# Decoder of four attention kinds, routed perceptrons and a quantised feed-forward

A Trainium2 kernel in raw Bass, and a series of changes to it. Each change is traced through the code, then its result is given.

The kernel runs several attention stages (future, memory, offset and causal), perceptrons with a router, and a quantised feed-forward over 16 batches of 112 tokens. In `attention`, step n treats three batches at once: PE projects and scores batch n, transposes and mixes batch n - 1, and spreads denominators and projects the output of batch n - 2. PSUM banks 0 to 3 hold scores, 4 and 5 transposed tiles, 6 and 7 projection units; bank 7 also holds the mix, and bank 6 the denominators and the output. ACT takes exponentials and copies, the vector engine takes maxima, shifts and sums, GpSimd normalises `mixT`, and SP loads inputs into two slots chosen by batch parity. Counting semaphores order all of it: `start` adds `AHEAD * per`, and `after(n, k)` waits for increment k of batch n.

## The inputs

The reference program's inputs, by name, type and shape:

~~~text
x: float32 [16, 112, 256]
ctx_1024: float32 [16, 375, 256]
mask_Bx1x1xS2_bk0: bool [16, 1, 1, 375]
L0_attn_W_qkvf: float32 [1024, 256]
L0_attn_W_conv: float32 [16, 16, 4]
L0_attn_W_proj: float32 [256, 256]
L0_attn_W_ff1: float32 [256, 1024]
L0_attn_W_ff2: float32 [1024, 256]
L0_attn_ln1_g: float32 [256]
L0_attn_ln1_b: float32 [256]
L0_attn_ln2_g: float32 [256]
L0_attn_ln2_b: float32 [256]
L0_xattn_Wq: float32 [256, 256]
L0_xattn_bq: float32 [256]
L0_xattn_Wk: float32 [256, 256]
L0_xattn_bk: float32 [256]
L0_xattn_Wv: float32 [256, 256]
L0_xattn_bv: float32 [256]
L0_xattn_Wo: float32 [256, 256]
L0_xattn_bo: float32 [256]
L0_xattn_m_k: float32 [1, 64, 256]
L0_xattn_m_v: float32 [1, 64, 256]
L0_ffn_router_w: float32 [8, 256]
L0_ffn_w_fc: float32 [8, 1024, 256]
L0_ffn_w_proj: float32 [8, 256, 1024]
L0_ffn_shared_fc: float32 [1024, 256]
L0_ffn_shared_proj: float32 [256, 1024]
L1_attn_qkv_w: float32 [768, 256]
L1_attn_qkv_b: float32 [768]
L1_attn_out_w: float32 [256, 256]
L1_attn_out_b: float32 [256]
L1_attn_gate_w: float32 [256, 256]
L1_attn_gate_b: float32 [256]
L1_attn_pos_bias: float32 [40, 16]
L1_attn_scale_embed: float32 [40, 16]
L1_attn_if_gain: float32 [16]
L1_xattn_Wq: float32 [256, 256]
L1_xattn_bq: float32 [256]
L1_xattn_Wk: float32 [256, 256]
L1_xattn_bk: float32 [256]
L1_xattn_Wv: float32 [256, 256]
L1_xattn_bv: float32 [256]
L1_xattn_Wo: float32 [256, 256]
L1_xattn_bo: float32 [256]
L1_ffn_clip_x: float32 [1]
L1_ffn_clip_down: float32 [1]
L1_ffn_w_gate: float32 [704, 256]
L1_ffn_w_up: float32 [704, 256]
L1_ffn_w_down: float32 [256, 704]
~~~

## The kernel

This version passes the check below. Parts that the changes do not touch are left out, as marked.

~~~python
from contextlib import ExitStack
import numpy as np
import concourse.bass as bass
from concourse import mybir
F32 = mybir.dt.float32
BF16 = mybir.dt.bfloat16
U8 = mybir.dt.uint8
ALU = mybir.AluOpType
ACT = mybir.ActivationFunctionType
X = mybir.AxisListType.X
P = 128
NB, T, D = 16, 112, 256
C = D // P
TOK = NB * T
S2, MEM = 375, 64
H, HD = 16, 16
HG = 4
NG = H // HG
PADW = NG * P
FUT = 4
G = 448
GROUPS = TOK // G
DFF, E = 1024, 8
M8 = DFF // P
INTER = 704
KC = 110
NKEY = 4 * KC
NEG = -1e30
EPS = 1e-5
ROUND = 12582912.0
QMAX = 127.0
OFFSETS = [o for o in sorted(set(range(33)) | {48, 64, 96, 128, 192, 256, 384})]
# ... lines 33 to 47 left out
AHEAD = 4
# ... lines 49 to 51 left out
    def start(self, eng):
        eng.sem_inc(self.sem, AHEAD * self.per)
    def after(self, step, k=0):
        return self.sem, step.times(self.per, AHEAD * self.per + k + 1)
# ... lines 56 to 60 left out
    def after(self, step):
        half = At(step.const // 2, [(r, c // 2) for r, c in step.regs])
        return self.sem(step), half.times(16 * self.per, 16 * self.per)
# ... lines 64 to 80 left out
class Scope:
# ... lines 82 to 86 left out
    def __exit__(self, *e):
        self.stack.__exit__(*e)
        if self.sems:
            with self.nc.Block() as block:
                @block.gpsimd
                def _(pool):
                    for sem in self.sems:
                        pool.sem_clear(sem)
            for sem in self.sems:
                self.nc.release_semaphore(sem)
    def semaphore(self, name):
        self.sems.append(self.nc.alloc_semaphore(f"{self.stage}_{name}"))
        return self.sems[-1]
    def sb(self, name, shape, dt=F32):
        return self.stack.enter_context(self.nc.sbuf_tensor(f"{self.stage}_{name}", shape, dt))
    def counter(self, name, per):
        return Signal(self.semaphore(name), per)
    def loads(self, name, per):
        return Loads([self.semaphore(f"{name}_{w}") for w in ("even", "odd")], per)
    def chain(self, name):
        return Chain(self.semaphore(name))
    def block(self):
        return self.stack.enter_context(self.nc.Block())
class NormSignals:
    def __init__(self, nc):
        self.mean, self.centered, self.squared, self.var, self.logvar, self.rstd, self.normed, self.affined = (
            Signal(nc.alloc_semaphore(f"norm_{name}"), 1)
# ... lines 114 to 186 left out
def perceptrons(nc, stage, psum, hT, accT, w_up, w_down, func, combine=None):
    nx = w_up.shape[0]
    gelu = func == ACT.Gelu
    with Scope(nc, stage) as s:
# ... lines 191 to 269 left out
        def _(dve):
# ... lines 271 to 274 left out
            def step(n, x, u, g, weighted):
                t = bass.ds(g * G, G)
                if not gelu:
                    for m in range(M8):
                        dve.wait_ge(*act_done.after(n, m))
                        dve.wait_ge(*hidden_read.after(n - 1, m))
                        nc.vector.tensor_tensor(hidden[:, m], relu[:, m % 2], relu[:, m % 2], ALU.mult).then_inc(hidden_ready.sem, 1)
                dve.wait_ge(*hidden_read.after(n, M8 - 1))
                dve.wait_ge(*added.after(n - 1))
                both = psum[:, 4:4 + C, 0:G]
                if gelu:
                    nc.vector.tensor_tensor(accT[:, :, t], accT[:, :, t], both, ALU.add).then_inc(added.sem, 1)
                    return
                if weighted:
                    dve.wait_ge(*weighed.after(x))
                    w = weight[:, u, t].unsqueeze(1).broadcast_to([P, C, G])
                    nc.vector.tensor_tensor(part[:], both, w, ALU.mult).then_inc(part_ready.sem, 1)
                    dve.wait_ge(*part_ready.after(n))
                    nc.vector.tensor_tensor(accT[:, :, t], accT[:, :, t], part[:], ALU.add).then_inc(added.sem, 1)
                else:
                    nc.vector.tensor_tensor(accT[:, :, t], accT[:, :, t], both, ALU.add).then_inc(part_ready.sem, 1)
# ... lines 296 to 302 left out
        def _(dve):
            nc.vector.tensor_tensor(dst[:], dst[:], src[:], ALU.add)
class Units:
# ... lines 306 to 316 left out
    def start_reads(self, eng, which):
        for sig in {sig for name, (sig, _) in self.read.items() if self.reader[name] == which}:
            sig.start(eng)
    def after_made(self, name, n):
        return self.made.after(n, self.order[name])
    def after_read(self, name, n):
        sig, k = self.read[name]
        return sig.after(n, k)
    def bank_before(self, name):
        before = [u for u, b, _ in self.all[:self.order[name]] if b == self.bank[name]]
        return before[-1] if before else None
    def last_in(self, bank):
        return [u for u, b, _ in self.all if b == bank][-1]
UNITS = {
    "future": [("q", 6, "act"), ("k", 7, "act"), ("f", 6, "act"), ("v", 7, "act"), ("qm", 6, "act"),
               ("up0", 7, "act"), ("up1", 6, "act"), ("kf0", 7, "dve"), ("kf1", 6, "dve"),
               ("vf0", 7, "act"), ("vf1", 6, "act")],
    "memory": [("q", 6, "dve")] + [(f"k{g}", 7 - g % 2, "act") for g in range(NG)]
              + [(f"v{g}", 7 - g % 2, "dve") for g in range(4)],
    "offset": [("k", 6, "dve"), ("v", 7, "dve")],
    "causal": [("q", 6, "dve"), ("k", 7, "dve"), ("v", 6, "dve")],
}
def attention(nc, stage, kind, psum, const, w, hT, accT, ctxT=None, qT_all=None, gateT=None, skewed=None):
    memory, future, offset = kind == "memory", kind == "future", kind == "offset"
    NS = 8 if memory else NG
    NT = H if memory else NG
    KEYS = NKEY if memory else T
    KR = KC if memory else T
    CHUNKS = NKEY // KC if memory else 1
    NCTX = S2 if memory else T
    SPREAD_SLOT = 1
    OUT_SLOT = NS - 1 if not memory else 4
    scale = 1.0 if future or offset else HD ** -0.5
    ident, identb, maskb = const["ident"], const["identb"], const["maskb"]
    with Scope(nc, stage) as s:
        hb = s.sb("hb", [P, 2, C, T])
        ctx = s.sb("ctx", [P, 2, C, NCTX]) if ctxT is not None else None
        qT = s.sb("qT", [P, 2, NG, T])
        kT = s.sb("kT", [P, 2, NG, NCTX + MEM if memory else T])
        v = s.sb("v", [P, 2, CHUNKS, H, 32])
# ... lines 357 to 389 left out
        probs_ready = s.counter("probs_ready", NS)
        tile_turned = s.counter("tile_turned", NT)
        turned_act = s.counter("turned_copied_by_act", NT // 2)
        turned_dve = s.counter("turned_copied_by_dve", NT // 2)
        mixed_in = s.counter("mixed_in", NT)
        dve_step = s.counter("dve_step", 6) if future else s.counter("scaled", NS) if offset else None
        biased = s.counter("biased", NS) if offset else None
        mix_copied = s.counter("mix_copied", 1)
        spread = s.counter("denominators_spread", 1)
        logged = s.counter("denominators_logged", 1)
        inverted = s.counter("denominators_inverted", 1)
        normed = s.counter("mix_normed", 1)
        gated = s.counter("mix_gated", 1) if offset else normed
        projected = s.counter("projected", 1)
        added = s.counter("added", 1)
        max_with_future = s.counter("max_with_future", NS) if future else None
        fexp = s.counter("future_exps", 1) if future else None
        ready = s.chain("ready")
        with nc.Block() as block:
            @block.sync
            def _(sp):
                for x in names:
                    ready.inc(sp.dma_start(wt[x][:], w[x][0]), 16)
                if offset:
                    ready.inc(sp.dma_start(bias[:], skewed["bias"]), 16)
                if memory:
                    ready.inc(sp.dma_start(mk[:], w["m_k"][0]), 16)
                    ready.inc(sp.dma_start(mv[:], w["m_v"][0]), 16)
                sp.wait_ge(ready.sem, ready.n)
            @block.vector
            def _(dve):
                nc.vector.memset(v[:], 1.0)
                if future:
                    nc.vector.memset(fmix[:], 1.0)
                if memory:
                    nc.vector.memset(probs[:, :, :, NKEY - 1:NKEY], 0.0)
                    nc.vector.memset(mvs[:], 1.0)
# ... lines 427 to 429 left out
                def _(dve):
                    for u in range(2):
                        nc.vector.tensor_scalar(kT[:, u, :, S2:S2 + MEM], mk[:], HD ** 0.5, None, ALU.mult)
                    nc.vector.tensor_scalar(mvs[:, :, 0:HD], mv[:], MEM ** 0.5, None, ALU.mult)
            with nc.Block() as block:
                @block.sync
                def _(sp):
                    first = S2 - 3 * KC
                    for u in range(2):
                        ready.inc(sp.dma_start(v[first:first + MEM, u, 3], mvs[:]), 16)
                    sp.wait_ge(ready.sem, ready.n)
# ... lines 441 to 452 left out
        def _(sp):
            with sp.Fori(0, NB // 2) as i:
                for u in range(2):
                    n = At(u, [(i, 2)])
                    sp.wait_ge(*units.after_made(units.all[-1][0], n - 2))
                    sp.dma_start(hb[:, u], hT[:, :, tok(n)]).then_inc(inputs.sem(n), 16)
                    if ctxT is not None:
                        src = ctxT[bass.ds(n.times(1), 1)].rearrange("o (c p) s -> p (o c) s", p=P)[:, :, 0:NCTX]
                        sp.dma_start(ctx[:, u], src).then_inc(inputs.sem(n), 16)
                    if offset:
                        start = sp.snap(n.times(H * T * T, T - 1))
                        sp.wait_ge(*dve_step.after(n - 2, NS - 1))
                        src = bass.AP(skewed["dram"].tensor, start, [[T - 1, T], [T * T, H], [1, T]])
                        sp.dma_start(factor[:, u], src).then_inc(factors.sem(n), 16)
                        sp.dma_start(qT[:, u], qT_all[:, :, tok(n)]).then_inc(inputs.sem(n), 16)
        @block.tensor
        def _(pe):
# ... lines 470 to 476 left out
                mm.then_inc(units.made.sem, 1)
            def front(n):
                u = n.parity
                pe.wait_ge(*inputs.after(n))
                for name, b, _ in units.all:
                    before = units.bank_before(name)
                    if before:
                        pe.wait_ge(*units.after_read(before, n))
                    else:
                        pe.wait_ge(*units.after_read(units.last_in(b), n - 1))
                        pe.wait_ge(*(mix_copied.after(n - 2) if b == 7 else added.after(n - 3)))
                    out = psum[:, b]
                    if name in ("q", "k") and not (name == "k" and memory):
                        src = hb if name == "q" else src_kv
                        product([(out[:, g * T:(g + 1) * T],
                                           [(wt["w" + name][:, c, g * P:(g + 1) * P], src[:, u, c, 0:T]) for c in range(C)])
                                          for g in range(NG)])
                    elif memory and name[0] == "k":
                        g = int(name[1])
                        product([(out[:, 0:S2], [(wt["wk"][:, c, g * P:(g + 1) * P], ctx[:, u, c, :]) for c in range(C)]
# ... lines 497 to 508 left out
                    elif name[:2] == "up":
                        m = int(name[2])
                        if m == 0:
                            pe.wait_ge(*units.after_read("f", n))
                        product([(out[:, f * T:(f + 1) * T], [(wt["conv"][:, f, :], fT[:, u, m, :])]) for f in range(FUT)])
                    else:
                        if name == "kf0":
                            pe.wait_ge(*units.after_read("up1", n))
                        half = int(name[2])
                        wx = wt["wkm" if name[0] == "k" else "wv"]
                        product([(out[0:T, f * D:(f + 1) * D],
                                           [(upT[:, u, c, 2 * half + f, :], wx[:, c, :]) for c in range(C)]) for f in range(2)])
            def scores(n, j):
                u = n.parity
                if j == 0:
                    for name in ("q", "k", "k3"):
                        if name in units.reader:
                            pe.wait_ge(*units.after_read(name, n))
                if memory:
                    pe.wait_ge(*probs_ready.after(n if j >= 2 else n - 1, (j - 2) % NS))
                    for b, h in enumerate(slot_heads(j)):
                        r = 32 * (h % HG)
                        mm = nc.tensor.matmul(psum[0:T, 2 * (j % 2) + b, 0:S2 + MEM], qT[r:r + 32, u, h // HG, :], kT[r:r + 32, u, h // HG, :], start=True, stop=True)
                else:
                    pe.wait_ge(*(dve_step if offset else shifted).after(n - 1, j))
                    if not offset:
                        nc.tensor.matmul(psum[0:T, j, 0:G], identb[0:T, 0:T], maskb[:], start=True, stop=False, skip_group_check=True)
                    for c, h in enumerate(slot_heads(j)):
                        r = 32 * j
                        mm = nc.tensor.matmul(psum[0:T, j, c * T:(c + 1) * T], qT[r:r + 32, u, c, :], kT[r:r + 32, u, c, :],
                                              start=offset, stop=True, skip_group_check=not offset)
                mm.then_inc(scored.sem, 1)
            def turn(n, i):
                u = n.parity
                pe.wait_ge(*probs_ready.after(n, last_slot(i)))
                pe.wait_ge(*(turned_act if i % 2 == 0 else turned_dve).after(n if i >= 2 else n - 1, ((i - 2) % NT) // 2))
                for k, (h, c) in enumerate(turn_tiles(i)):
                    col = h if memory else i * NG + k
                    mm = nc.tensor.transpose(psum[0:KR, 4 + i % 2, k * T:(k + 1) * T], probs[:, u, col, c * KR:(c + 1) * KR], ident[0:T, 0:T])
                mm.then_inc(tile_turned.sem, 1)
            def mix(n, i, last):
                u = n.parity
                if i == 0:
                    for name in ("v", "v3"):
                        if name in units.reader:
                            pe.wait_ge(*units.after_read(name, n))
                    pe.wait_ge(*units.after_read(units.last_in(7), n if last else n + 1))
                    pe.wait_ge(*mix_copied.after(n - 1))
                    if future:
                        pe.wait_ge(*dve_step.after(n, 5))
                        for g in range(NG):
                            nc.tensor.matmul(psum[:, 7, g * T:(g + 1) * T], fmix[:, u, HG * g:HG * (g + 1)].rearrange("p h e -> p (h e)"),
                                             ident[0:T, 0:T], start=g == 0, stop=False, skip_group_check=True)
                wait_for = turned_act if i % 2 == 0 else turned_dve
                pe.wait_ge(*wait_for.after(n, i // 2))
                for k, (h, c) in enumerate(turn_tiles(i)):
# ... lines 565 to 567 left out
                mm.then_inc(mixed_in.sem, 1)
            def spread_denominators(n, last):
                pe.wait_ge(*units.after_read(units.last_in(6), At(NB - 1) if last else n + 2))
                pe.wait_ge(*added.after(n - 1))
                pe.wait_ge(*mix_copied.after(n))
                nc.tensor.matmul(psum[:, 6, 0:NG * T], const["spreader"][:], mixT[:, n.parity], start=True, stop=True).then_inc(spread.sem, 1)
            def output(n):
                pe.wait_ge(*gated.after(n))
                pe.wait_ge(*inverted.after(n))
                for m in range(C):
                    for g in range(NG):
                        mm = nc.tensor.matmul(psum[:, 6, m * T:(m + 1) * T], wt["wo"][:, g, m * P:(m + 1) * P], mixT[:, n.parity, g * T:(g + 1) * T],
                                              start=g == 0, stop=g == NG - 1)
                mm.then_inc(projected.sem, 1)
            def step(n, now=True, mid=True, end=True):
                if now:
                    front(n)
                for j in range(NS):
                    if end and j == SPREAD_SLOT:
                        spread_denominators(n - 2, not now)
                    if end and j == OUT_SLOT:
                        output(n - 2)
                    if mid:
                        for i in range(j * NT // NS, (j + 1) * NT // NS):
                            turn(n - 1, i)
                            if i >= 2:
                                mix(n - 1, i - 2, not now)
                    if now:
                        scores(n, j)
                if mid:
                    mix(n - 1, NT - 2, not now)
                    mix(n - 1, NT - 1, not now)
            batch_steps(pe, step)
        @block.scalar
        def _(act):
            units.start_reads(act, "act")
            for x in [probs_ready, turned_act, mix_copied, logged, inverted] + ([fexp] if future else []):
                x.start(act)
            nc.scalar.preload_act_table_set("natural_log_exp_and_others")
            def read(name, n, out, in_, **how):
                act.wait_ge(*units.after_made(name, n))
                nc.scalar.activation(out, in_, ACT.Identity if "bias" in how else ACT.Copy, **how).then_inc(units.read[name][0].sem, 1)
            def front(n):
                u = n.parity
                for name, b, eng in units.all:
                    if eng != "act":
# ... lines 614 to 625 left out
                    elif name == "f":
                        act.wait_ge(*units.after_made("vf1", n - 2))
                        read(name, n, fT[:, u], psum[:, b, 0:C * T].rearrange("p (c t) -> p c t", c=C))
                    elif name == "v":
                        act.wait_ge(*mixed_in.after(n - 2, NT - 1))
                        read(name, n, v[0:T, u, 0, :, 0:HD], psum[0:T, b, 0:D].rearrange("p (h d) -> p h d", h=H))
                    elif name == "qm":
                        act.wait_ge(*units.after_read("kf1", n - 2))
                        read(name, n, qm[:, u], psum[0:T, b, 0:D])
                    elif name[:2] == "up":
                        read(name, n, upT[:, u, int(name[2])], psum[:, b, 0:G].rearrange("p (f t) -> p f t", f=FUT))
                    else:
                        if name == "vf0":
                            act.wait_ge(*dve_step.after(n - 2, 4))
                        k = int(name[2])
                        read(name, n, vf[:, u, 2 * k:2 * k + 2], psum[0:T, b, :].rearrange("p (f d) -> p f d", f=2))
            def exps(n, j):
                u = n.parity
                if memory:
                    act.wait_ge(*shifted.after(n, j))
                    act.wait_ge(*tile_turned.after(n - 2, 2 * j + 1))
                    for b, h in enumerate(slot_heads(j)):
                        e = nc.scalar.activation(probs[:, u, h, 0:S2 + MEM], psum[0:T, 2 * (j % 2) + b, 0:S2 + MEM], ACT.Exp, bias=negmax[:, u, h:h + 1], scale=scale)
                else:
                    act.wait_ge(*shifted.after(n, j))
                    x = probs[:, u, j * NG:(j + 1) * NG, :]
                    e = nc.scalar.activation(x, x, ACT.Exp, scale=scale)
                e.then_inc(probs_ready.sem, 1)
            def copy_turned(n, i):
                act.wait_ge(*tile_turned.after(n, i))
                act.wait_ge(*mixed_in.after(n if i >= 4 else n - 1, (i - 4) % NT))
                nc.scalar.copy(turned[0:KR, i % 4], psum[0:KR, 4 + i % 2, 0:G].rearrange("p (k t) -> p k t", k=4)).then_inc(turned_act.sem, 1)
            def invert(n):
                u = n.parity
                act.wait_ge(*spread.after(n))
                act.wait_ge(*normed.after(n - 2))
                nc.scalar.activation(rden[:, u], psum[:, 6, 0:NG * T], ACT.Ln).then_inc(logged.sem, 1)
                act.wait_ge(*logged.after(n))
                nc.scalar.activation(rden[:, u], rden[:, u], ACT.Exp, scale=-1.0).then_inc(inverted.sem, 1)
            def step(n, now=True, mid=True, end=True):
                if now:
                    front(n)
                for j in range(NS):
                    if mid:
                        for i in range(j * NT // NS, (j + 1) * NT // NS):
                            if i % 2 == 0:
                                copy_turned(n - 1, i)
                    if end and j == SPREAD_SLOT:
                        invert(n - 2)
                    if now:
                        exps(n, j)
                if now and future:
                    act.wait_ge(*dve_step.after(n, 2))
                    act.wait_ge(*dve_step.after(n - 2, 4))
                    nc.scalar.activation(fprob[:, n.parity], fscore[:, n.parity], ACT.Exp).then_inc(fexp.sem, 1)
                if mid:
                    act.wait_ge(*mixed_in.after(n - 1, NT - 1))
                    act.wait_ge(*projected.after(n - 3))
                    nc.scalar.copy(mixT[:, (n - 1).parity], psum[:, 7, 0:NG * T]).then_inc(mix_copied.sem, 1)
            batch_steps(act, step)
        @block.vector
        def _(dve):
            units.start_reads(dve, "dve")
            for x in [maxed, shifted, turned_dve, added] + ([dve_step, max_with_future] if future else []) + ([dve_step, biased] if offset else []):
                x.start(dve)
            def read(name, n, out, in_, other, op=ALU.add):
                dve.wait_ge(*units.after_made(name, n))
                nc.vector.tensor_tensor(out, in_, other, op).then_inc(units.read[name][0].sem, 1)
            def front(n):
                u = n.parity
                for name, b, eng in units.all:
                    if eng != "dve":
                        continue
# ... lines 699 to 703 left out
                    elif name[0] == "v":
                        dve.wait_ge(*mixed_in.after(n - 2, NT - 1))
                        c = int(name[1]) if memory else 0
                        rows = min(KC, S2 - c * KC) if memory else T
                        read(name, n, v[0:rows, u, c, :, 0:HD], psum[0:rows, b, 0:D].rearrange("p (h d) -> p h d", h=H),
                             wt["bv"][0:rows, :].rearrange("p (h d) -> p h d", h=H))
                    else:
                        if name == "kf0":
                            dve.wait_ge(*units.after_read("qm", n))
                            dve.wait_ge(*dve_step.after(n - 1, 0))
                        k = int(name[2])
                        read(name, n, qk[:, 2 * k:2 * k + 2], psum[0:T, b, :].rearrange("p (f d) -> p f d", f=2),
                             qm[:, u].unsqueeze(1).broadcast_to([T, 2, D]), ALU.mult)
                if future:
                    dve.wait_ge(*units.after_read("kf1", n))
                    dve.wait_ge(*dve_step.after(n - 2, 2))
                    dve.wait_ge(*fexp.after(n - 2))
                    nc.vector.tensor_reduce(fscore[:, u], qk[:].rearrange("p f (h d) -> p f h d", d=HD), X, ALU.add).then_inc(dve_step.sem, 1)
                    dve.wait_ge(*dve_step.after(n, 0))
                    dve.wait_ge(*max_with_future.after(n - 2, NS - 1))
                    nc.vector.tensor_reduce(fmax[:, u], fscore[:, u].rearrange("p f h -> p h f"), X, ALU.max).then_inc(dve_step.sem, 1)
            def shift(n, j):
                u = n.parity
                dve.wait_ge(*scored.after(n, j))
                mx = heads_view(rowmax[:, u], j)
                if memory:
                    nc.vector.tensor_reduce(mx, psum[0:T, 2 * (j % 2):2 * (j % 2) + 2, 0:S2 + MEM], X, ALU.max).then_inc(maxed.sem, 1)
                    dve.wait_ge(*maxed.after(n, j))
                    dve.wait_ge(*probs_ready.after(n - 2, j))
                    nc.vector.tensor_scalar(heads_view(negmax[:, u], j), mx, -scale, None, ALU.mult).then_inc(shifted.sem, 1)
                    return
                x = probs[:, u, j * NG:(j + 1) * NG, :]
                src = psum[0:T, j, 0:G].rearrange("p (c s) -> p c s", c=NG)
                dve.wait_ge(*tile_turned.after(n - 2, j))
                if offset:
                    f = factor[:, u].rearrange("p (c j) s -> p j c s", j=HG)[:, j]
                    bj = bias[:].rearrange("p (c j) s -> p j c s", j=HG)[:, j]
                    if j == 0:
                        dve.wait_ge(*factors.after(n))
                    nc.vector.scalar_tensor_tensor(x, f, 1.0, src, ALU.add, ALU.mult).then_inc(dve_step.sem, 1)
                    dve.wait_ge(*dve_step.after(n, j))
                    nc.vector.scalar_tensor_tensor(x, x, HD ** -0.5, bj, ALU.mult, ALU.add).then_inc(biased.sem, 1)
                    dve.wait_ge(*biased.after(n, j))
                    src = x
                nc.vector.tensor_reduce(mx, src, X, ALU.max).then_inc(maxed.sem, 1)
                dve.wait_ge(*maxed.after(n, j))
                if future:
                    dve.wait_ge(*dve_step.after(n, 1))
                    nc.vector.tensor_tensor(mx, mx, heads_view(fmax[:, u], j), ALU.max).then_inc(max_with_future.sem, 1)
                    dve.wait_ge(*max_with_future.after(n, j))
                nc.vector.tensor_tensor(x, src, mx.unsqueeze(2).broadcast_to([T, NG, T]), ALU.subtract).then_inc(shifted.sem, 1)
            def copy_turned(n, i):
                dve.wait_ge(*tile_turned.after(n, i))
                dve.wait_ge(*mixed_in.after(n if i >= 4 else n - 1, (i - 4) % NT))
                nc.vector.tensor_copy(turned[0:KR, i % 4], psum[0:KR, 4 + i % 2, 0:G].rearrange("p (k t) -> p k t", k=4)).then_inc(turned_dve.sem, 1)
            def future_centered(n):
                u = n.parity
                dve.wait_ge(*max_with_future.after(n, NS - 1))
                nc.vector.tensor_tensor(fscore[:, u], fscore[:, u], rowmax[:, u].unsqueeze(1).broadcast_to([T, FUT, H]), ALU.subtract).then_inc(dve_step.sem, 1)
            def future_mix(n):
                u = n.parity
                dve.wait_ge(*fexp.after(n))
                dve.wait_ge(*units.after_read("vf1", n))
                dve.wait_ge(*dve_step.after(n - 1, 5))
                dve.wait_ge(*mixed_in.after(n - 2, 0))
                nc.vector.tensor_reduce(fmix[:, u, :, HD:HD + 1].rearrange("p h e -> p (h e)"), fprob[:, u].rearrange("p f h -> p h f"), X, ALU.add).then_inc(dve_step.sem, 1)
                w4 = weighted[:].rearrange("p f (h d) -> p (f h) d", d=HD)
                v4 = vf[:, u].rearrange("p f (h d) -> p (f h) d", d=HD)
                p4 = fprob[:, u].rearrange("p f h -> p (f h)").unsqueeze(2).broadcast_to([T, FUT * H, HD])
                nc.vector.tensor_tensor(w4, v4, p4, ALU.mult).then_inc(dve_step.sem, 1)
                dve.wait_ge(*dve_step.after(n, 4))
                nc.vector.tensor_reduce(fmix[:, u, :, 0:HD], weighted[:].rearrange("p f (h d) -> p h d f", d=HD), X, ALU.add).then_inc(dve_step.sem, 1)
            def add_output(n):
                dve.wait_ge(*projected.after(n))
                out = psum[:, 6, 0:C * T].rearrange("p (c t) -> p c t", c=C)
                if future:
                    nc.vector.tensor_tensor(accT[:, :, tok(n)], accT[:, :, tok(n)], out, ALU.add).then_inc(added.sem, 1)
                    return
                for c in range(C):
                    a = nc.vector.scalar_tensor_tensor(accT[:, c, tok(n)], out[:, c], wt["bo"][:, c:c + 1], accT[:, c, tok(n)], ALU.add, ALU.add)
                a.then_inc(added.sem, 1)
            def step(n, now=True, mid=True, end=True):
                if now:
                    front(n)
                for j in range(NS):
                    if mid:
                        for i in range(j * NT // NS, (j + 1) * NT // NS):
                            if i % 2:
                                copy_turned(n - 1, i)
                    if end and j == OUT_SLOT:
                        add_output(n - 2)
                    if now:
                        shift(n, j)
                if now and future:
                    future_centered(n)
                if now and future:
                    future_mix(n)
            batch_steps(dve, step)
        @block.gpsimd
        def _(pool):
            normed.start(pool)
            if offset:
                gated.start(pool)
            def normalise(n):
                u = n.parity
                pool.wait_ge(*inverted.after(n))
                nc.gpsimd.tensor_tensor(mixT[:, u], mixT[:, u], rden[:, u], ALU.mult).then_inc(normed.sem, 1)
                if offset:
                    pool.wait_ge(*normed.after(n))
                    m = mixT[:, u].rearrange("p (g t) -> p g t", g=NG)
                    nc.gpsimd.tensor_tensor(m, m, gateT[:, :, tok(n)], ALU.mult).then_inc(gated.sem, 1)
            with pool.Fori(0, NB // 2) as i:
                for u in range(2):
                    normalise(At(u, [(i, 2)]))
def offset_factors(nc, psum, w, hT, qT_all, gateT, skewed):
    with Scope(nc, "prep") as s:
        names = ("wq", "bq", "gate_w", "gate_b", "gain", "rel")
        wt = {x: s.sb(x, list(w[x][1])) for x in names}
        loaded = s.chain("weights_loaded")
        with nc.Block() as block:
            @block.sync
            def _(sp):
                for x in names:
                    loaded.inc(sp.dma_start(wt[x][:], w[x][0]), 16)
                sp.wait_ge(loaded.sem, loaded.n)
# ... lines 829 to 832 left out
        with nc.Block() as block:
# ... lines 834 to 849 left out
            def _(act):
                gate_read.start(act)
                nc.scalar.preload_act_table(ACT.Sigmoid)
                with act.Fori(0, GROUPS) as g:
                    n, t = At(0, [(g, 1)]), bass.ds(g * G, G)
                    for k in range(NG):
                        act.wait_ge(*made.after(n, NG + k))
                        nc.scalar.activation(gateT[:, k, t], psum[:, NG + k, 0:G], ACT.Sigmoid, bias=wt["gate_b"][:, k:k + 1]).then_inc(gate_read.sem, 1)
            @block.vector
            def _(dve):
                q_read.start(dve)
                gained.start(dve)
                with dve.Fori(0, GROUPS) as g:
# ... lines 863 to 866 left out
                    for k in range(NG):
                        dve.wait_ge(*gate_read.after(n, k))
                        nc.vector.tensor_scalar(gateT[:, k, t], gateT[:, k, t], wt["gain"][:, k:k + 1], None, ALU.mult).then_inc(gained.sem, 1)
        qb = s.sb("qb", [P, 2, NG, T])
        rows = s.sb("rows", [T, 2, H, T])
# ... lines 872 to 880 left out
        def head_rows(u, j):
            return rows[:, u].rearrange("p (c j) s -> p j c s", j=HG)[:, j]
        def bank(u, j):
            return psum[0:T, 4 * u + j, 0:G]
        @block.sync
        def _(sp):
            for pair in batches(sp):
                for n in pair:
                    sp.wait_ge(*product.after(n - 2, NG - 1))
                    sp.dma_start(qb[:, n.parity], qT_all[:, :, tok(n)]).then_inc(queries.sem(n), 16)
                for n in pair:
                    start = sp.snap(n.times(H * T * T))
                    sp.wait_ge(*even.after(n, NG // 2 - 1))
                    sp.wait_ge(*odd.after(n, NG // 2 - 1))
                    dst = bass.AP(skewed.tensor, start, [[T, T], [T * T, H], [1, T]])
                    sp.dma_start(dst, rows[:, n.parity]).then_inc(stored.sem(n), 16)
            for n in (At(NB - 2), At(NB - 1)):
                sp.wait_ge(*stored.after(n))
# ... lines 899 to 915 left out
        def _(act):
            even.start(act)
            for pair in batches(act):
                for n in pair:
                    wait_stored(act, n)
                    for j in (0, 2):
                        act.wait_ge(*product.after(n, j))
                        nc.scalar.copy(head_rows(n.parity, j), bank(n.parity, j).rearrange("p (c s) -> p c s", c=NG)).then_inc(even.sem, 1)
        @block.vector
        def _(dve):
            odd.start(dve)
            for pair in batches(dve):
                for n in pair:
                    wait_stored(dve, n)
                    for j in (1, 3):
                        dve.wait_ge(*product.after(n, j))
                        nc.vector.tensor_copy(head_rows(n.parity, j), bank(n.parity, j).rearrange("p (c s) -> p c s", c=NG)).then_inc(odd.sem, 1)
# ... lines 933 to 945 left out
        def _(sp):
            sp.dma_start(rw[:], w_router.rearrange("(c p) e -> p c e", p=P)).then_inc(loaded.sem, 16)
            sp.wait_ge(copied.sem, 1)
            sp.dma_start(combine.rearrange("e (b t) -> (e b) t", t=T), rowsE[:]).then_inc(stored.sem, 16)
            sp.wait_ge(stored.sem, 16)
        @block.tensor
        def _(pe):
            pe.wait_ge(loaded.sem, 16)
            for b in range(NB):
                for c in range(C):
                    mm = nc.tensor.matmul(psum[0:T, 0, b * E:(b + 1) * E], hT[:, c, b * T:(b + 1) * T], rw[:, c, :], start=c == 0, stop=c == C - 1)
            mm.then_inc(scored.sem, 1)
            pe.wait_ge(chain.sem, links)
            nc.tensor.transpose(psum[:, 1, 0:T], byexpert[:].rearrange("p e b -> p (e b)"), const["ident"][0:T, 0:T]).then_inc(turned.sem, 1)
        @block.scalar
        def _(act):
            act.wait_ge(chain.sem, 2)
            nc.scalar.activation(t["prob"][:], t["shifted"][:], ACT.Exp).then_inc(exped.sem, 1)
            act.wait_ge(turned.sem, 1)
            nc.scalar.copy(rowsE[:], psum[:, 1, 0:T]).then_inc(copied.sem, 1)
# ... lines 966 to 999 left out
def quantised(nc, psum, const, w, hT, accT):
    NT_, FULL, REST = 6, 4, 96
# ... lines 1002 to 1029 left out
            def _(sp):
                for dst, src in ((wg, w["gate"]), (wu, w["up"])):
                    ld.inc(sp.dma_start(dst[:, 0:FULL], src[0:FULL * P].rearrange("(m p) n -> p m n", p=P)), 16)
                    ld.inc(sp.dma_start(dst[0:REST, FULL:NT_], src[FULL * P:INTER].rearrange("(m p) n -> p m n", p=REST)), 16)
                ld.inc(sp.dma_start(wd[:], w["down"].rearrange("(c p) n -> p c n", p=P)), 16)
                ld.inc(sp.dma_start(clips[:, 0:1], w["clip_x"].unsqueeze(0).broadcast_to([P, 1])), 16)
                ld.inc(sp.dma_start(clips[:, 1:2], w["clip_down"].unsqueeze(0).broadcast_to([P, 1])), 16)
                sp.wait_ge(ld.sem, ld.n)
            @block.vector
            def _(dve):
                for x in (wmax, hmax):
                    nc.vector.memset(x[:], 1.0)
                nc.vector.memset(sc[:], 0.0)
# ... lines 1043 to 1069 left out
            def _(pool):
                pool.wait_ge(vx.sem, 1)
                nc.gpsimd.partition_all_reduce(sc[:, 1:2], sc[:, 0:1], P, bass.bass_isa.ReduceOp.max).then_inc(gx.sem, 1)
            @block.scalar
            def _(act):
                nc.scalar.activation(clip_sig[:], clips[:], ACT.Sigmoid).then_inc(ax.sem, 1)
                act.wait_ge(vx.sem, 4)
                for rows, a, col, (p, o, width) in pieces():
                    nc.scalar.activation(big[0:rows, p, o:o + width], a, ACT.Identity, bias=const["round"][0:rows, 0:1], scale=winv[0:rows, col:col + 1]).then_inc(ax.sem, 1)
# ... lines 1079 to 1095 left out
            def _(act):
                for k, (p, m, c, rows) in enumerate(turns):
                    act.wait_ge(tp.sem, k + 1)
                    src = psum[:, k % 8, :].bitcast(BF16)
                    if p < 2:
                        nc.scalar.copy((wgT, wuT)[p][:, c, first[m]:first[m] + rows], src[:, 0:rows]).then_inc(tr.sem, 1)
                    else:
                        nc.scalar.copy(wdT[0:rows, m, c * P:(c + 1) * P], src[0:rows, 0:P]).then_inc(tr.sem, 1)
# ... lines 1104 to 1132 left out
            def _(act):
                gated.start(act)
                nc.scalar.preload_act_table(ACT.Silu)
                with act.Fori(0, GROUPS) as g:
                    n = At(0, [(g, 1)])
                    for m, rows in tiles:
                        act.wait_ge(*up_made.after(n, 2 * m))
                        act.wait_ge(*joined.after(n if m >= 2 else n - 1, (m - 2) % NT_))
                        nc.scalar.activation(gates[0:rows, m % 2], psum[0:rows, 2 * (m % 3), 0:G], ACT.Silu, scale=both[0:rows, m:m + 1]).then_inc(gated.sem, 1)
# ... lines 1142 to 1157 left out
            def _(dve):
                def link(ins):
                    dve.wait_ge(hx.sem, hx.inc(ins))
                link(nc.vector.tensor_reduce(sc[:, 4:5], hmax[:], X, ALU.max))
                dve.wait_ge(hg.sem, 1)
                link(nc.vector.scalar_tensor_tensor(sc[:, 6:7], sc[:, 5:6], 1.0 / QMAX, clip_sig[:, 1:2], ALU.mult, ALU.mult))
                link(nc.vector.reciprocal(sc[:, 7:8], sc[:, 6:7]))
                link(nc.vector.tensor_scalar(outs[:], wscale[:, 2 * NT_:2 * NT_ + C], sc[:, 6:7], None, ALU.mult))
            @block.gpsimd
            def _(pool):
                pool.wait_ge(hx.sem, 1)
                nc.gpsimd.partition_all_reduce(sc[:, 5:6], sc[:, 4:5], P, bass.bass_isa.ReduceOp.max).then_inc(hg.sem, 1)
# ... lines 1170 to 1176 left out
        def _(act):
            scaled.start(act)
            with act.Fori(0, GROUPS) as g:
                n, t = At(0, [(g, 1)]), bass.ds(g * G, G)
                for m, rows in tiles:
                    nc.scalar.activation(h[0:rows, m, t], h[0:rows, m, t], ACT.Identity, bias=const["round"][0:rows, 0:1], scale=sc[0:rows, 7:8]).then_inc(scaled.sem, 1)
# ... lines 1183 to 1211 left out
def decoder(nc, a, out, stages=6):
    with ExitStack() as stack:
        def sb(name, shape, dt=F32):
            return stack.enter_context(nc.sbuf_tensor(name, shape, dt))
        psum = stack.enter_context(nc.psum_tensor("psum", [P, 8, 512], F32))
# ... lines 1217 to 1234 left out
        loaded = Chain(nc.alloc_semaphore("constants_loaded"))
        with nc.Block() as block:
            @block.sync
            def _(sp):
                for dst, src in ((xT[:], a["xT"].rearrange("(c p) t -> p c t", p=P)), (ident[:], a["ident"]), (spreader[:], a["spreader"]), (maskf[:], a["causal"]),
                                 (rank[:], a["rank"]), (rowf[:], a["maskrow"]), (ln1[:], a["ln1"]), (ln2[:], a["ln2"]),
                                 (flags[:], a["mask"])):
                    loaded.inc(sp.dma_start(dst, src), 16)
                sp.wait_ge(loaded.sem, loaded.n)
            @block.vector
            def _(dve):
                nc.vector.memset(averager[:], 1.0 / D)
                nc.vector.memset(eps[:], EPS)
                nc.vector.memset(rnd[:], ROUND)
        with nc.Block() as block:
            @block.vector
            def _(dve):
                nc.vector.tensor_copy(identb[:], ident[:])
                nc.vector.tensor_copy(maskb[:].rearrange("p (g s) -> p g s", g=HG), maskf[:].unsqueeze(1).broadcast_to([T, HG, T]))
                nc.vector.tensor_copy(maskrow[:], rowf[:])
                nc.vector.tensor_scalar(masked[:], flags[:].bitcast(U8), NEG, None, ALU.mult)
        ns = NormSignals(nc)
        def dram(name, shape):
            return nc.dram_tensor(name, shape, F32).ap()
# ... lines 1259 to 1266 left out
        with nc.sbuf_tensor("yT", [P, C, TOK], F32) as yT:
# ... lines 1268 to 1286 left out
        if stages > 3:
            layer_norm(nc, "n5", ns, psum, averager, xT, hT, eps)
            with nc.sbuf_tensor("qT_all", [P, NG, TOK], F32) as qT_all, nc.sbuf_tensor("gateT", [P, NG, TOK], F32) as gateT:
# ... lines 1290 to 1305 left out
        with nc.Block() as block:
            @block.sync
            def _(sp):
                done = Chain(nc.alloc_semaphore("stored"))
                done.inc(sp.dma_start(out.rearrange("(c p) t -> p c t", p=P), xT[:]), 16)
                sp.wait_ge(done.sem, done.n)
# ... lines 1312 to 1372 left out
def kernel(**inputs):
# ... lines 1374 to 1377 left out
    a = {k[3:]: nc.dram_tensor(k, v.shape, mybir.dt.from_np(v.dtype), kind="ExternalInput").ap() for k, v in fed.items()}
    out = nc.dram_tensor("out_xT", (D, TOK), F32, kind="ExternalOutput").ap()
# ... lines 1380 to 1383 left out
~~~

## The check

Each version is built for the chip and then run in the instruction-level simulator with its race detector on. The run must end, and the outputs must be finite and agree with the reference within bounds. A version can fail by a data race (a PSUM bank conflict among them), a semaphore race, a deadlock, NaN or inf, wrong values, a read of memory that it has not written, or a refusal by the build. The simulator fills memory that was never written with NaN and refuses most reads of bytes that still belong to an earlier tile.

## Change 1, to the kernel above

~~~diff
--- before.py
+++ after.py
@@ -326,15 +326,15 @@
         before = [u for u, b, _ in self.all[:self.order[name]] if b == self.bank[name]]
         return before[-1] if before else None
     def last_in(self, bank):
-        return [u for u, b, _ in self.all if b == bank][-1]
+        return ([None] + [u for u, b, _ in self.all if b == bank])[-1]
 UNITS = {
-    "future": [("q", 6, "act"), ("k", 7, "act"), ("f", 6, "act"), ("v", 7, "act"), ("qm", 6, "act"),
-               ("up0", 7, "act"), ("up1", 6, "act"), ("kf0", 7, "dve"), ("kf1", 6, "dve"),
-               ("vf0", 7, "act"), ("vf1", 6, "act")],
-    "memory": [("q", 6, "dve")] + [(f"k{g}", 7 - g % 2, "act") for g in range(NG)]
-              + [(f"v{g}", 7 - g % 2, "dve") for g in range(4)],
-    "offset": [("k", 6, "dve"), ("v", 7, "dve")],
-    "causal": [("q", 6, "dve"), ("k", 7, "dve"), ("v", 6, "dve")],
+    "future": [("q", 6, "act"), ("f", 4, "act"), ("k", 5, "act"), ("qm", 6, "act"), ("up0", 4, "act"),
+               ("up1", 5, "act"), ("v", 6, "act"), ("kf0", 4, "dve"), ("kf1", 5, "dve"),
+               ("vf0", 6, "act"), ("vf1", 4, "act")],
+    "memory": [("q", 6, "dve"), ("k0", 4, "act"), ("k1", 5, "act"), ("k2", 6, "act"), ("k3", 4, "act"),
+               ("v0", 5, "dve"), ("v1", 6, "dve"), ("v2", 4, "dve"), ("v3", 5, "dve")],
+    "offset": [("k", 6, "dve"), ("v", 4, "dve")],
+    "causal": [("q", 6, "dve"), ("k", 4, "dve"), ("v", 5, "dve")],
 }
 def attention(nc, stage, kind, psum, const, w, hT, accT, ctxT=None, qT_all=None, gateT=None, skewed=None):
     memory, future, offset = kind == "memory", kind == "future", kind == "offset"
@@ -344,7 +344,6 @@
     KR = KC if memory else T
     CHUNKS = NKEY // KC if memory else 1
     NCTX = S2 if memory else T
-    SPREAD_SLOT = 1
     OUT_SLOT = NS - 1 if not memory else 4
     scale = 1.0 if future or offset else HD ** -0.5
     ident, identb, maskb = const["ident"], const["identb"], const["maskb"]
@@ -484,7 +483,7 @@
                         pe.wait_ge(*units.after_read(before, n))
                     else:
                         pe.wait_ge(*units.after_read(units.last_in(b), n - 1))
-                        pe.wait_ge(*(mix_copied.after(n - 2) if b == 7 else added.after(n - 3)))
+                        pe.wait_ge(*(added.after(n - 3) if b == 6 else (turned_act if b == 4 else turned_dve).after(n - 2, NT // 2 - 1)))
                     out = psum[:, b]
                     if name in ("q", "k") and not (name == "k" and memory):
                         src = hb if name == "q" else src_kv
@@ -538,21 +537,22 @@
                         mm = nc.tensor.matmul(psum[0:T, j, c * T:(c + 1) * T], qT[r:r + 32, u, c, :], kT[r:r + 32, u, c, :],
                                               start=offset, stop=True, skip_group_check=not offset)
                 mm.then_inc(scored.sem, 1)
-            def turn(n, i):
+            def turn(n, i, last):
                 u = n.parity
+                if i < 2 and not last and units.last_in(4 + i):
+                    pe.wait_ge(*units.after_read(units.last_in(4 + i), n + 1))
                 pe.wait_ge(*probs_ready.after(n, last_slot(i)))
                 pe.wait_ge(*(turned_act if i % 2 == 0 else turned_dve).after(n if i >= 2 else n - 1, ((i - 2) % NT) // 2))
                 for k, (h, c) in enumerate(turn_tiles(i)):
                     col = h if memory else i * NG + k
                     mm = nc.tensor.transpose(psum[0:KR, 4 + i % 2, k * T:(k + 1) * T], probs[:, u, col, c * KR:(c + 1) * KR], ident[0:T, 0:T])
                 mm.then_inc(tile_turned.sem, 1)
-            def mix(n, i, last):
+            def mix(n, i):
                 u = n.parity
                 if i == 0:
                     for name in ("v", "v3"):
                         if name in units.reader:
                             pe.wait_ge(*units.after_read(name, n))
-                    pe.wait_ge(*units.after_read(units.last_in(7), n if last else n + 1))
                     pe.wait_ge(*mix_copied.after(n - 1))
                     if future:
                         pe.wait_ge(*dve_step.after(n, 5))
@@ -583,20 +583,20 @@
                 if now:
                     front(n)
                 for j in range(NS):
-                    if end and j == SPREAD_SLOT:
+                    if now:
+                        scores(n, j)
+                    if end and j == 0:
                         spread_denominators(n - 2, not now)
                     if end and j == OUT_SLOT:
                         output(n - 2)
                     if mid:
                         for i in range(j * NT // NS, (j + 1) * NT // NS):
-                            turn(n - 1, i)
+                            turn(n - 1, i, not now)
                             if i >= 2:
-                                mix(n - 1, i - 2, not now)
-                    if now:
-                        scores(n, j)
+                                mix(n - 1, i - 2)
                 if mid:
-                    mix(n - 1, NT - 2, not now)
-                    mix(n - 1, NT - 1, not now)
+                    mix(n - 1, NT - 2)
+                    mix(n - 1, NT - 1)
             batch_steps(pe, step)
         @block.scalar
         def _(act):
@@ -670,10 +670,10 @@
                         for i in range(j * NT // NS, (j + 1) * NT // NS):
                             if i % 2 == 0:
                                 copy_turned(n - 1, i)
-                    if end and j == SPREAD_SLOT:
-                        invert(n - 2)
                     if now:
                         exps(n, j)
+                    if end and j == 0:
+                        invert(n - 2)
                 if now and future:
                     act.wait_ge(*dve_step.after(n, 2))
                     act.wait_ge(*dve_step.after(n - 2, 4))
@@ -786,14 +786,14 @@
                 if now:
                     front(n)
                 for j in range(NS):
+                    if now:
+                        shift(n, j)
                     if mid:
                         for i in range(j * NT // NS, (j + 1) * NT // NS):
                             if i % 2:
                                 copy_turned(n - 1, i)
                     if end and j == OUT_SLOT:
                         add_output(n - 2)
-                    if now:
-                        shift(n, j)
                 if now and future:
                     future_centered(n)
                 if now and future:
~~~

The change moves projection units from bank 7 to banks 4 and 5, adapts the waits in `front`, `turn` and `mix`, and reorders the slot work on three engines. Two things are to be checked: whether units and transposed tiles overwrite each other in banks 4 and 5 only after the earlier contents are read, and whether the new slot orders leave no cycle of waits.

Tile i goes to bank `4 + i % 2`; ACT copies even tiles and the vector engine odd ones, NT // 2 each. In `front(n)` the first unit of bank 4 or 5 waits for index `NT // 2 - 1` of batch n - 2, its last tile there, and for the previous batch's last unit; later units wait for `units.after_read(before, n)`. Conversely, `turn` of batch n - 1 with i < 2 waits for batch n's last unit in its bank, and tile i waits for tile i - 2. The offset kind has no unit in bank 5, so nothing is skipped there. Bank 7 holds only mixes, guarded by `mix_copied.after(n - 1)`.

In slot j PE issues `scores(n, j)` first, and the vector engine runs `shift(n, j)` first. ACT's `copy_turned` then `exps(n, j)` need, beyond earlier work, only this slot's turn and shift; PE asks for that `probs_ready` two slots later (memory) or in the next step. The spread in slot 0 needs the fronts and step n - 1. `invert` follows it, ahead of `output` in slot 3 or 4. Every wait is fed by earlier work.

Verdict: it passes the check.

Result: the version passed the check.

## Change 2, to the kernel above

~~~diff
--- before.py
+++ after.py
@@ -686,7 +686,7 @@
         @block.vector
         def _(dve):
             units.start_reads(dve, "dve")
-            for x in [maxed, shifted, turned_dve, added] + ([dve_step, max_with_future] if future else []) + ([dve_step, biased] if offset else []):
+            for x in [maxed, shifted, turned_dve, inverted, normed, added] + ([dve_step, max_with_future] if future else []) + ([dve_step, biased, gated] if offset else []):
                 x.start(dve)
             def read(name, n, out, in_, other, op=ALU.add):
                 dve.wait_ge(*units.after_made(name, n))
~~~

The change adds `inverted` and `normed`, and for the offset kind `gated`, to the counters that the vector engine starts. Two things are to be checked: whether the total starting value of each of these counters agrees with the `AHEAD` that `after` assumes, and whether the waits on `inverted`, `normed` and `gated` still order the accesses to `rden` and `mixT`.

`inverted` has `per` 1, so one `start` adds 4. ACT's list still contains `inverted`, and the vector engine now adds another 4, which makes 8. `normed` is started by GpSimd and again by the vector engine, also 8, and in the offset kind so is `gated`. `after(n)` asks for n + 5, which assumes a start of 4; with 8, batches 0 to 3 are granted before any instruction has incremented the counter.

GpSimd's `normalise` has one wait before its multiply, `pool.wait_ge(*inverted.after(n))`, which asks for 5 in batch 0. It passes as soon as both starts have run. The multiply reads `mixT[:, u]`, whose first writer is ACT's `nc.scalar.copy(mixT[:, (n - 1).parity], psum[:, 7, 0:NG * T])` at the end of step 1, after all mixing of batch 0. No other line holds GpSimd back, so it reads `mixT` before anything was written there. `gated` also releases `output` too early, but `output(0)` follows a spread that waits for `mix_copied`, so GpSimd's read is met first.

Verdict: it reads memory that it has not written, or goes out of bounds.

Result: the version read memory that it had not written, or went out of bounds.

~~~text
RuntimeError: Attempt to read data for sbuf tensor a0_mixT (id: 39) accessed memory that's uninitialized
~~~

## Change 3, to the kernel above

~~~diff
--- before.py
+++ after.py
@@ -484,7 +484,7 @@
                         pe.wait_ge(*units.after_read(before, n))
                     else:
                         pe.wait_ge(*units.after_read(units.last_in(b), n - 1))
-                        pe.wait_ge(*(mix_copied.after(n - 2) if b == 7 else added.after(n - 3)))
+                        pe.wait_ge(*(added.after(n - 3) if b == 6 else (turned_act if b == 4 else turned_dve).after(n - 2, NT // 2 - 1)))
                     out = psum[:, b]
                     if name in ("q", "k") and not (name == "k" and memory):
                         src = hb if name == "q" else src_kv
~~~

The change makes the first unit of a bank other than 6 wait in `front` for `turned_act` or `turned_dve` of batch `n - 2`, where bank 7 waited for `mix_copied`. Two things are to be checked: whether bank 7 is rewritten only after the mix of batch `n - 2` has been copied into `mixT`, and whether the wait on `turned_dve` can always be met when `front` reaches it.

All units of the printed `UNITS` lie in banks 6 and 7, so the new branch serves bank 7, through `turned_dve`. In the future kind the mixes of batch n - 2 accumulate in bank 7 during PE's step n - 1, and ACT copies them with `nc.scalar.copy(mixT[:, (n - 1).parity], psum[:, 7, 0:NG * T])` at the end of that step. PE then enters `front(n)` and writes `k` into bank 7. Before it stand the read of `vf0` of batch n - 1, done in ACT's front, and `turned_dve.after(n - 2, 1)`, the copy of tile 3, which `mix(n - 2, 3)` itself awaits. The waits of `q` concern bank 6. None covers ACT's copy, so `k` of batch 2 is written while batch 0's mix is read: the same-bank collision of the Trainium skill's page "PSUM — Partial Sum Buffer", and the sums are lost.

The vector engine makes the copy of tile 3 in slot 3 of step n - 1, from a transpose PE issued in that slot. That precedes `front(n)`, so the wait can always be met; it just orders the wrong reader.

Verdict: it fails with a data race.

Result: the version failed with a data race.

~~~text
PsumBankConflict: PSUM bank conflict (core 0): Activation READ(psum) and the earlier PE WRITE(psum) both use PSUM bank 7, partitions 0-31, and nothing orders them: the earlier instruction is PE instruction #219 and engine Activation is only synchronized with PE instructions through #204. Two engines may not access one 2048-byte PSUM bank within the same 32-partition quadrant at the same time, reads included and whether or not their bytes overlap (here partitions 0-127 on PE and 0-127 on Activation): the bank is one single-ported RAM per partition and the hardware does not arbitrate. On trn2 the NEFF runs to completion and NRT reports TRAINIUM_NC_ERROR_TYPE_PSUM_COLLISION (NRT_EXEC_COMPLETED_WITH_ERR, code 1004), a colliding read can return corrupted data and a colliding Activation or DVE write is mostly dropped; measured for every pairing of a PE write, an Activation read or write and a DVE read or write in one block, clean across quadrants and across banks. Order the two with a semaphore wait, or put them on different banks. (neuron-cc's scheduler fences such pairs, in a pass concourse does not run; Tile serializes the accesses to each PSUM bank.)
[cut]
~~~

## Change 4, on top of change 1

~~~diff
--- before.py
+++ after.py
@@ -483,7 +483,7 @@
                         pe.wait_ge(*units.after_read(before, n))
                     else:
                         pe.wait_ge(*units.after_read(units.last_in(b), n - 1))
-                        pe.wait_ge(*(added.after(n - 3) if b == 6 else (turned_act if b == 4 else turned_dve).after(n - 2, NT // 2 - 1)))
+                        pe.wait_ge(*(mix_copied.after(n - 2) if b == 7 else added.after(n - 3)))
                     out = psum[:, b]
                     if name in ("q", "k") and not (name == "k" and memory):
                         src = hb if name == "q" else src_kv
~~~

The change makes the first unit in banks 4 and 5 wait in `front` for `added` of batch `n - 3` in place of `turned_act` or `turned_dve` of batch `n - 2`. Two things are to be checked: whether the tiles of batch `n - 2` are copied into `turned` before `front` overwrites those banks, and whether the wait on `added` can be met there without a cycle.

At the end of step n - 1 PE issues `mix(n - 2, NT - 2)` and `mix(n - 2, NT - 1)`. Each begins with `pe.wait_ge(*wait_for.after(n, i // 2))`: the even one on `turned_act` with index (NT - 2) // 2, the odd one on `turned_dve` with (NT - 1) // 2. Both are NT // 2 - 1, the last copy out of bank 4 and out of bank 5. `front(n)` stands behind these waits in PE's own stream, so all tiles of batch n - 2 are in `turned` before a unit is written there. The previous batch's units in those banks are covered by `units.after_read(units.last_in(b), n - 1)`, which stays.

In each table the first unit lies in bank 6 and already waits for `added.after(n - 3)`, so banks 4 and 5 ask for a value PE has passed. `add_output(n - 3)` raises it in `OUT_SLOT` of the vector engine's step n - 1, from the `projected` that PE issues in that slot of step n - 1. Neither needs anything from `front(n)`, and no circle arises.

Verdict: it passes the check.

Result: the version passed the check.

## Change 5, to the kernel above

~~~diff
--- before.py
+++ after.py
@@ -483,8 +483,7 @@
                     if before:
                         pe.wait_ge(*units.after_read(before, n))
                     else:
-                        pe.wait_ge(*units.after_read(units.last_in(b), n - 1))
-                        pe.wait_ge(*(mix_copied.after(n - 2) if b == 7 else added.after(n - 3)))
+                        pe.wait_ge(*(added.after(n - 3) if b == 6 else (turned_act if b == 4 else turned_dve).after(n - 2, NT // 2 - 1)))
                     out = psum[:, b]
                     if name in ("q", "k") and not (name == "k" and memory):
                         src = hb if name == "q" else src_kv
~~~

The change removes from `front` the wait for the previous batch's last read of a bank, and makes banks other than 6 wait for `turned_act` or `turned_dve` in place of `mix_copied`. Two things are to be checked: whether bank 7's mix is copied into `mixT` before `front` overwrites it, and whether the previous batch's units in banks 6 and 7 are read before their banks are rewritten.

The mix of batch n - 2 fills bank 7 in PE's step n - 1, and ACT copies it to `mixT` at that step's end. The first unit there, `k` in the future kind, now waits for `turned_dve.after(n - 2, 1)`, a copy that `mix(n - 2, 3)` itself awaits. ACT's read of the mix is therefore uncovered. The first mix is batch 0's, in step 1, so this fault first bites with `k` of batch 2.

Bank 6's last unit is `("vf1", 6, "act")`. PE makes it at the end of `front(0)`; its four `scores` calls then wait for `q`, `k` and `shifted`, none for `vf1`. The spread, which waits for `units.last_in(6)`, has no batch in step 0. `front(1)` then writes `q` into bank 6 behind its inputs and `added.after(n - 3)`, 1 - 3 + 5 = 3, below the starting 4. ACT may still be reading `vf1` of batch 0 there, a collision by the Trainium skill's page "PSUM — Partial Sum Buffer". This comes a whole step before the mix is hit, and ahead of `k` of batch 1 over `vf0`.

Verdict: it fails with a data race.

Result: the version failed with a data race.

~~~text
PsumBankConflict: PSUM bank conflict (core 0): PE WRITE(psum) and the earlier Activation READ(psum) both use PSUM bank 6, partitions 0-31, and nothing orders them: the earlier instruction is Activation instruction #41 and engine PE is only synchronized with Activation instructions through #39. Two engines may not access one 2048-byte PSUM bank within the same 32-partition quadrant at the same time, reads included and whether or not their bytes overlap (here partitions 0-111 on Activation and 0-127 on PE): the bank is one single-ported RAM per partition and the hardware does not arbitrate. On trn2 the NEFF runs to completion and NRT reports TRAINIUM_NC_ERROR_TYPE_PSUM_COLLISION (NRT_EXEC_COMPLETED_WITH_ERR, code 1004), a colliding read can return corrupted data and a colliding Activation or DVE write is mostly dropped; measured for every pairing of a PE write, an Activation read or write and a DVE read or write in one block, clean across quadrants and across banks. Order the two with a semaphore wait, or put them on different banks. (neuron-cc's scheduler fences such pairs, in a pass concourse does not run; Tile serializes the accesses to each PSUM bank.)
[cut]
~~~
